# A change to a kernel

A Trainium2 kernel in raw Bass. Each change is traced through the code before it is run; then its result is given, and at the end why.

## The inputs

From the reference program:

~~~python
kernel_name = 'mk_adaln_ffn_d2_seqx_r8_7c649d'
~~~

The reference program's inputs, by name, type and shape:

~~~text
x: float32 [64, 32, 512]
cond_512: float32 [64, 64]
L0_cond_weights: float32 [4, 32, 32, 3]
L0_cond_biases: float32 [4, 32]
L0_cond_mod_w: float32 [4, 32, 64]
L0_cond_mod_b: float32 [4, 32]
L0_ffn_gate_w: float32 [16, 512]
L0_ffn_bias: float32 [16]
L0_ffn_Wg: float32 [16, 256, 512]
L0_ffn_Wu: float32 [16, 256, 512]
L0_ffn_Wd: float32 [16, 512, 256]
L0_ffn_Sg: float32 [256, 512]
L0_ffn_Su: float32 [256, 512]
L0_ffn_Sd: float32 [512, 256]
L1_cond_weights: float32 [4, 32, 32, 3]
L1_cond_biases: float32 [4, 32]
L1_cond_mod_w: float32 [4, 32, 64]
L1_cond_mod_b: float32 [4, 32]
L1_ffn_W_base: float32 [512, 512]
L1_ffn_b_base: float32 [512]
L1_ffn_W_gate: float32 [8, 512]
L1_ffn_A: float32 [8, 16, 512]
L1_ffn_B: float32 [8, 512, 16]
~~~

## The kernel

This version passes the check below. Parts that the changes do not touch are left out, as marked.

~~~python
import numpy as np
from contextlib import ExitStack
import concourse.bass as bass
import concourse.mybir as mybir
P = 128
B, C, L = 64, 32, 512
SPG = P // C
NG = B * C // P
STYLE, LAYERS, TAPS = 64, 4, 3
NTAP = 17
HC = L // P
E0, TOP0, I0 = 16, 4, 256
IC = I0 // P
E1, R1, TOP1 = 8, 16, 2
GU = 2 * I0
NA = E1 + E1 * R1
PACK = HC * (L + NA) + L
DOWN = HC * GU
NPACK = 1 + E0 + 1
# ... lines 20 to 23 left out
CONV_SCALE = 1.0 / float(np.sqrt(C * TAPS ** 2))
EPS = 1e-8
BLUR = 0.125
KM, K2, K1, K0 = 6, 8, 7, 9
# ... lines 28 to 34 stand in the diff
C_E = P
C_P = C_E + E0
# ... lines 37 to 39 left out
C_ONE = C_TRI + P
C_T = C_ONE + P
C_END = C_T + TILES
def build(nc, a, out):
    F, R, I, U = mybir.dt.float32, mybir.dt.float32r, mybir.dt.int32, mybir.dt.uint32
    ALU, ACT, AX = mybir.AluOpType, mybir.ActivationFunctionType, mybir.AxisListType
    ADD, SUB, MUL = ALU.add, ALU.subtract, ALU.mult
    ds = bass.ds
    ctx = ExitStack()
    with ctx:
        top = [nc.sbuf_base]
        def at(name, shape, dt, offset=None):
            size = int(np.prod(shape[1:])) * 4
            if offset is None:
                offset = (top[0] + 31) // 32 * 32
                top[0] = offset + size
            return nc.alloc_sbuf_tensor_at(name, shape, dt, offset=offset), offset
        def new(name, shape, dt=F):
            return at(name, shape, dt)[0]
        pack, pack_at = at("pack", [P, 4, 2, PACK], R)
        SLOT = 2 * PACK
# ... lines 61 to 64 left out
        A2 = new("A2", [P, 2, 2, K2, C], R)
        A1 = new("A1", [P, 2, 2, K1 * C], R)
        top[0] = max(top[0], slot3 + SLOT * 4)
        rawp, rawp_at = at("rawp", [P, 2, PACK], F)
        kernel0, kernel0_at = at("composite", [P, 2, 2, STEPS5, 2, 2 * PART2], R)
        raw1, _ = at("raw1", [P, PACK], F, kernel0_at)
        raws = [rawp[:, 0, :], raw1[:, :], rawp[:, 1, :]]
# ... lines 72 to 79 stand in the diff
        tin, tin_at = at("tin", [P, 2, L], F)
        sg, sg_at = at("sg", [P, 2, I0], F)
        z, z_at = at("z", [P, 2, I0], F)
        zT, zT_at = at("zT", [P, 2, 2, IC, P], R)
        ty = at("ty", [P, 2, L], F, crow_at)[0]
# ... lines 85 to 95 stand in the diff
        logit = new("logit", [P, 2, E0])
        tg = new("tg", [P, 2, E0])
# ... lines 98 to 107 left out
        picked = new("picked", [P, 2, E0])
        before = new("before", [P, E0])
# ... lines 110 to 115 stand in the diff
        plan = new("plan", [P, 10, E0])
        plani = new("plani", [P, 2, E0], I)
# ... lines 118 to 172 left out
        def both_ends(rows, u, n):
            flat, q = rows[:, :, :].rearrange("p u l -> p (u l)"), L - n
            cut, first = ((flat[:, 0:2 * q], 0), (flat[:, 2 * n:2 * L], L - 2 * n))[u]
            return cut.rearrange("p (e q) -> p e q", q=q)[:, :, first:first + n]
# ... lines 177 to 189 left out
        bank = [ctx.enter_context(nc.psum_tensor(f"bank{k}", [P, 512], F)) for k in range(8)]
        xtok = nc.dram_tensor("token_x", (NG * P, L), F).ap()
# ... lines 192 to 197 left out
        RANK = P
# ... lines 199 to 201 left out
        def hold(eng, semaphore, count):
            eng.wait_ge(semaphore, count)
            eng.nop(nofuse=True)
        def wait(eng, semaphore, count):
            eng.wait_ge(semaphore, count)
        def sem(name):
            return ctx.enter_context(nc.semaphore(name))
# ... lines 209 to 212 left out
        s_gate_in = sem("gate_in")
# ... lines 214 to 234 left out
        s_bias_step = sem("bias_steps")
# ... lines 236 to 243 left out
        s_edges = sem("edges_ready")
        s_blank1 = sem("ends_zeroed")
        s_ranked = sem("ranks_read")
        s_x0 = sem("x_loaded")
        s_x1 = [sem(f"x1_loaded{u}") for u in range(2)]
        s_xh = [sem(f"x_high{c}") for c in range(2)]
# ... lines 250 to 256 stand in the diff
        s_gate = [sem(f"gate_sums{c}") for c in range(2)]
        s_logit = sem("gate_logits")
        s_tanh = sem("gate_tanh")
        s_score = sem("score_steps")
        s_low = sem("low_rank_steps")
        s_saved = [sem(f"crow_saved{u}") for u in range(2)]
        s_hot = sem("one_hots")
        s_rank = sem("ranks")
# ... lines 265 to 274 left out
        s_raw = [sem(f"raw_pack_in{u}") for u in range(3)]
# ... lines 276 to 309 left out
        NB = NG // 2
# ... lines 311 to 325 left out
        def place_kernel(eng, c, g):
            u = g % 2
            if g > 1:
                eng.wait_ge(s_conv[c], g - 1)
            else:
                eng.wait_ge(s_blank, 1 + c)
            hold(eng, s_a0, NG * c + g + 1)
            for pair in range(2):
                for b in range(2):
                    src = compact(c, g)[(2 * pair + b) * C:(2 * pair + b + 1) * C, :]
                    for q in range(2):
                        first = (1 - q) * PART2
                        eng.dma_start(kernel0[64 * q + C * b:64 * q + C * b + C, u, pair, :, b, :].bitcast(F),
                                      src[:, first:first + STEPS5 * 2 * PART2]
                                      .rearrange("p (d n) -> p d n", d=STEPS5).bitcast(F))\
                           .then_inc(s_placed[c][u], 16)
        @block.sync
        def _(sp):
            sp.dma_start(vec[:, :, :, :], a["vecs"]).then_inc(s_setup_in[0], 16)
            sp.dma_start(styl[:, :], a["style_t"]).then_inc(s_setup_in[0], 16)
# ... lines 346 to 348 left out
            def both_phases(dst, rows, loaded):
                for q in range(2):
                    sp.dma_start(dst[64 * q:64 * q + 64, :, 0:L - q], rows.rearrange("(a p) l -> p a l", a=2)[:, :, q:L])\
                      .then_inc(loaded, 16)
            both_phases(xrow, a["x"][0], s_x0)
            by_row = a["x"].rearrange("g p l -> p g l")
            for e, cols in enumerate((slice(0, 7), slice(L - 7, L))):
# ... lines 356 to 362 stand in the diff
                sp.wait_ge(s_xl[0], g)
# ... lines 364 to 371 stand in the diff
                place_kernel(sp, 0, u)
            sp.wait_ge(s_fw[1], 1)
            sp.dma_start(fw1d, fw[1][:, :, :].rearrange("p k n -> p (k n)")).then_inc(s_fw_out, 16)
            for i in range(NB):
                for u in range(2):
# ... lines 377 to 390 stand in the diff
                for u in range(2):
                    load(i + 1, u, xtok, (2 * i + 2 + u) * P)
# ... lines 393 to 403 left out
            sp.wait_ge(s_pk, 2 * NPACK)
# ... lines 405 to 463 left out
        def a3_high(act, n):
# ... lines 465 to 468 left out
            for w in range(2):
                ins = act.activation(A3[:, 0, w, :], k3[:, c, :, :].rearrange("p m n -> p (m n)"), ACT.Copy,
                                     scale=scale_of(c, 2, 2 * (n % NB) + w))
# ... lines 472 to 480 left out
        def a1_high(act, n):
# ... lines 482 to 484 left out
            for w in range(2):
                ins = act.activation(A1[:, 0, w, :], bank[3][:, w * 256:w * 256 + K1 * C],
                                     ACT.Copy, scale=scale_of(c, 0, 2 * (n % NB) + w))
            ins.then_inc(s_a1h, 1)
        def a0_high(act, c, g):
# ... lines 490 to 492 left out
            act.activation(taps_of(c, g, 0), bank[4 + g % 2][:, 0:K0 * C], ACT.Copy,
                           scale=mod_s[:, c, 0, g:g + 1]).then_inc(s_a0h, 1)
        def x_rows(c, g):
            return xrow if c == 0 or g % 2 == 0 else xrow_b
        def x_high(act, c, g):
# ... lines 498 to 500 left out
            else:
                act.wait_ge(s_x1[u], 32 * (g // 2 + 1))
# ... lines 503 to 531 stand in the diff
            c = n // NB
            dve.wait_ge(s_a3h, n + 1)
# ... lines 534 to 537 left out
        def a2_low(dve, n):
            c = n // NB
            dve.wait_ge(s_a2h, n + 1)
            for w in range(2):
                flat = lambda p, w=w: A2[:, p, w, :, :].rearrange("p m n -> p (m n)")
                ins = lower(dve, flat(1), bank[2][:, w * 256:w * 256 + 256], scale_of(c, 1, 2 * (n % NB) + w), flat(0))
            ins.then_inc(s_a2, 1)
        def a1_low(dve, n):
            c = n // NB
            dve.wait_ge(s_a1h, n + 1)
            for w in range(2):
                lower(dve, A1[:, 1, w, :], bank[3][:, w * 256:w * 256 + K1 * C],
                      scale_of(c, 0, 2 * (n % NB) + w), A1[:, 0, w, :]).then_inc(s_a1, 1)
        def a0_low(dve, c, g):
            dve.wait_ge(s_a0h, c * NG + g + 1)
            lower(dve, taps_of(c, g, 1), bank[4 + g % 2][:, 0:K0 * C], mod_s[:, c, 0, g:g + 1],
                  taps_of(c, g, 0)).then_inc(s_a0, 1)
        def x_low(dve, c, g):
            u = g % 2
# ... lines 557 to 575 stand in the diff
            for lhs, rhs in terms:
                for p, q in PARTS:
                    mm = pe.matmul(dst, lhs(p), rhs(q), start=start and k == 0, stop=stop and k == n - 1)
                    k += 1
            return mm
        def products_into(pe, terms):
            n = len(terms) * len(PARTS)
            k = 0
            for dst, lhs, rhs in terms:
                for p, q in PARTS:
                    mm = pe.matmul(dst, lhs(p), rhs(q), start=k == 0, stop=k == n - 1, skip_group_check=True)
                    k += 1
            return mm
        def products_aside(pe, dst, terms):
            for n, (lhs, rhs) in enumerate(terms):
                pe.matmul(dst, lhs(0), rhs(slice(0, 2)), start=n == 0, stop=False)
                mm = pe.matmul(dst[:, 0, :], lhs(1), rhs(0), start=False, stop=n == len(terms) - 1)
# ... lines 593 to 602 left out
        def back1(pe, n):
# ... lines 604 to 606 left out
            both = bank[3][:, :].rearrange("p (w m n) -> p w m n", w=2, n=C)
# ... lines 608 to 610 left out
        def back0(pe, g):
# ... lines 612 to 615 left out
            products_into(pe, [(bank[4 + u][:, (2 - k) * C:(2 - k + K1) * C], lambda p, k=k: bt[c][:, p, k, :],
                                lambda q: A1[:, q, u, :]) for k in range(TAPS)]).then_inc(s_p0, 1)
        def apply(pe, c, g):
            u = g % 2
            pe.wait_ge(s_placed[c][u], 128 * (g // 2 + 1))
# ... lines 621 to 627 stand in the diff
                                lambda q, d=d: xin[:, u, q, pair, 2 * REACH - d:2 * REACH - d + PH])
                               for d in range(STEPS5)])
            mm.then_inc(s_conv[c], 1)
# ... lines 631 to 639 stand in the diff
            for k in range(3):
                for j in range(4):
                    mm = pe.transpose(bank[first + k][:, j * P:(j + 1) * P], fw[c][:, 4 * k + j, :], ident)
                mm.then_inc(s_turned[c], 1)
        def back_taps_high(act, c, first):
            for k in range(3):
                act.wait_ge(s_turned[c], k + 1)
                act.activation(bt[c][:, 0, 4 * k:4 * k + 4, :].rearrange("p k n -> p (k n)"), bank[first + k][:, :],
                               ACT.Copy).then_inc(s_bth[c], 1)
        def back_taps_low(dve, c, first):
            for k in range(3):
                dve.wait_ge(s_bth[c], k + 1)
                flat = lambda p: bt[c][:, p, 4 * k:4 * k + 4, :].rearrange("p k n -> p (k n)")
                dve.tensor_tensor(flat(1), bank[first + k][:, :], flat(0).bitcast(F), SUB).then_inc(s_bt[c], 1)
        def ends_sums(pe, j, stage):
            c, e = min(j, 1), (ends0 if j == 0 else ends1)
            f, G = (fw[0] if j == 0 else fw[2]), e["G"]
            two = lambda t, n: t[:, :].rearrange("p (e n) -> p e n", e=2, n=n * G)
            cut = lambda t, n, first, size: two(t, n)[:, :, first * G:(first + size) * G]
            to = lambda b, at_, size: bank[b][:, at_ * G:(at_ + 2 * size) * G].rearrange("p (e n) -> p e n", e=2)
# ... lines 660 to 675 left out
            for dst, parts in terms:
                for k, (n, rhs) in enumerate(parts):
                    mm = pe.matmul(dst, f[:, n, :], rhs, start=k == 0, stop=k == len(parts) - 1)
            mm.then_inc(s_ends, 1)
        def ends_evict(dve, link, j, stage):
            c, e = min(j, 1), (ends0 if j == 0 else ends1)
            G = e["G"]
            g0 = max(j - 1, 0) * G
            of = lambda v: v[:, c, g0:g0 + G]
# ... lines 685 to 689 left out
            if stage == 0:
                into(e["y"][:, 2 * G:14 * G], bank[6][:, 0:12 * G], 12, 0).then_inc(s_endsv, 1)
            elif stage == 1:
                for h in range(2):
                    link(into(e["u"][h][:, G:11 * G], bank[7][:, (12 * h + 1) * G:(12 * h + 11) * G], 10, 1))
                for h, at_ in ((0, 1), (1, 10)):
                    one = e["u"][h][:, at_ * G:(at_ + 1) * G]
                    ins = dve.scalar_tensor_tensor(out=one, in0=bia[:, c, 1, g0:g0 + G], scalar=-0.125, in1=one,
                                                   op0=MUL, op1=ADD)
                ins.then_inc(s_endsv, 1)
            elif stage == 2:
                for h in range(2):
                    link(into(e["v"][h][:, G:9 * G], bank[6][:, (12 + 8 * h) * G:(20 + 8 * h) * G], 8, 2))
                dve.tensor_tensor(e["e"][:, :], e["v"][0][:, :], e["v"][1][:, :], ADD)
                ends = lambda t, first, size: t[:, :].rearrange("p (e n) -> p e n", e=2)[:, :, first * G:(first + size) * G]
# ... lines 705 to 713 stand in the diff
            pe.matmul(bank[6 * c][:, 256 + stage * NG:256 + (stage + 1) * NG], rsum[:, c, stage, :], src,
                      start=True, stop=True).then_inc(s_bsum, 1)
        def bias_evict(dve, link, c, stage):
# ... lines 717 to 719 left out
            link(dve.scalar_tensor_tensor(out=v, in0=bank[6 * c][:, 256 + stage * NG:256 + (stage + 1) * NG], scalar=gain,
                                          in1=scl[:, c, stage + 1, :], op0=MUL, op1=MUL))
            if stage < 2:
                dve.scalar_tensor_tensor(out=v, in0=bia[:, c, stage + 1, :], scalar=2.0, in1=v,
                                         op0=MUL, op1=ADD).then_inc(s_bias_step, 1)
            else:
                dve.tensor_scalar(beta[:, c, :], v, vec[:, c, 1, 3:4], None, ADD).then_inc(s_bias_step, 1)
        def XT(u):
            return [(lambda p, j=j: xT[:, u, p, j, :]) for j in range(HC)]
        @block.scalar
        def _(act):
            def squares(c):
                act.wait_ge(s_setup_in[1 + c], 16)
                for lay, src in ((0, 0), (1, 12), (2, 6), (3, 9)):
                    ins = act.activation(csq[c][:, 3 * lay:3 * lay + 3, :], craw[c][:, src:src + 3, :], ACT.Square,
                                         scale=CONV_SCALE)
# ... lines 736 to 744 left out
            def gate_tanh(i):
                act.wait_ge(s_logit, i + 1)
                act.activation(tg[:, :, :], logit[:, :, :], ACT.Tanh, scale=0.5).then_inc(s_tanh, 1)
# ... lines 748 to 755 left out
            act.activation(warm[:, 0:1], ident[:, 0:1], ACT.Tanh)
# ... lines 757 to 768 stand in the diff
                conv_rows(act, 0, 2 * i)
# ... lines 770 to 779 left out
                    a0_high(act, 0, 2 * n + 1)
# ... lines 781 to 786 stand in the diff
                act.activation(xT[:, u, 0, :, :].rearrange("p c t -> p (c t)"), bank[6 + u][:, :], ACT.Copy)\
                   .then_inc(s_txh, 1)
            def zt_high(h, u):
                act.wait_ge(s_tzt, 2 * h + u + 1)
                act.activation(zT[:, u, 0, :, :].rearrange("p c t -> p (c t)"), bank[2 + u][:, 0:I0], ACT.Copy)\
# ... lines 792 to 795 left out
            def rows(h, u):
                act.wait_ge(s_tdn, 2 * h + u + 1)
                act.wait_ge(s_tys[u], 16 * h + 16)
                act.activation(ty[:, u, :], bank[4 + u][:, :], ACT.Copy).then_inc(s_ty, 1)
            for u in range(2):
                act.sem_inc(s_tys[u], 16)
            def save(h, u, dst, k):
                hold(act, s_ty, 2 * h + u + 1 + CREDIT)
                act.dma_start(dst[ds(k * P, P), :], ty[:, u, :]).then_inc(s_tys[u], 16)
# ... lines 805 to 835 left out
            def low_high(g):
                u = g % 2
                act.wait_ge(s_ht, g + 1)
                act.activation(hwT[:, u, 0, :], bank[2 + u][:, HT:HT + P], ACT.Copy).then_inc(s_hth, 1)
# ... lines 840 to 873 left out
        def _(pe):
            pe.wait_ge(s_setup_in[0], 48)
            sview = styl[:, :].rearrange("k (g b) -> k b g", b=SPG)
            def styles(c):
                if c:
                    pe.wait_ge(s_mod_in, 16)
                for layer in range(LAYERS):
                    for b in range(SPG):
                        mm = pe.matmul(bank[4 * c][:, layer * NG:(layer + 1) * NG], modT[:, c, layer, b, :],
                                       sview[:, b, :], start=b == 0, stop=b == SPG - 1)
                mm.then_inc(s_sty, 1)
            def demods(c):
                pe.wait_ge(s_sq, c + 1)
                for layer in range(LAYERS):
                    mm = pe.matmul(bank[7 - 2 * c][:, layer * NG:(layer + 1) * NG], csq[c][:, 3 * layer, :],
                                   dtmp[:, c, layer, :], start=True, stop=True)
                mm.then_inc(s_dsum, 1)
# ... lines 891 to 895 left out
            def gate(i, first=6):
                for u in range(2):
                    pe.wait_ge(s_xtl[0], 2 * i + u + 1)
# ... lines 899 to 901 left out
            def ranks(i, b, cols=(RANK, RANK + E0)):
                pe.wait_ge(s_hot, i + 1)
                for u in range(2):
                    dst = bank[b][:, cols[u]:cols[u] + E0]
                    pe.matmul(dst, con[:, C_TRI:C_TRI + P], picked[:, u, :], start=True, stop=False)
                    if u == 1:
                        pe.matmul(dst, con[:, C_ONE:C_ONE + P], picked[:, 0, :], start=False, stop=False)
                    mm = pe.matmul(dst, con[:, C_ONE:C_ONE + P], before[:, :], start=False, stop=True)
                mm.then_inc(s_rank, 1)
# ... lines 911 to 928 left out
            for i in range(NB):
                n = i + 1
                if n < NB:
                    if n == 1:
                        pe.wait_ge(s_bt[1], 3)
# ... lines 934 to 949 stand in the diff
                        turn_rows(pe, 0, 2 * i - 2 + u)
                if n < NB:
                    back0(pe, 2 * n)
                apply(pe, 0, 2 * i + 1)
                if i > 0:
# ... lines 955 to 963 stand in the diff
                ranks(NB - 1, LAST + 1)
# ... lines 965 to 969 left out
            def turn(h, u):
                pe.wait_ge(s_tx[u], 16 * h + 16)
                for j in range(HC):
                    mm = pe.transpose(bank[6 + u][:, j * P:(j + 1) * P], tin[:, u, j * P:(j + 1) * P], ident)
                mm.then_inc(s_txt, 1)
            def up(h, u, package, half):
                ready, where = package
                if half == 0:
                    hold(pe, s_pk, ready)
                    pe.wait_ge(s_txl, 2 * h + u + 1)
                js = range(HC // 2) if half == 0 else range(HC // 2, HC)
                mm = products(pe, bank[u][:, :],
                              [(XT(u)[j], lambda p, j=j: where(p, j * GU)) for j in js],
                              start=half == 0, stop=half == 1)
                if half == 1:
                    mm.then_inc(s_tup, 1)
            def turn_z(h, u):
                pe.wait_ge(s_tz, 2 * h + u + 1)
                for j in range(IC):
                    mm = pe.transpose(bank[2 + u][:, j * P:(j + 1) * P], z[:, u, j * P:(j + 1) * P], ident)
                mm.then_inc(s_tzt, 1)
# ... lines 991 to 997 left out
            def tiles(h0, n, package, between=()):
                def pair(i):
# ... lines 1000 to 1033 left out
            flat = pack[:, :, :, :].rearrange("p s h n -> p (s h n)")
            def chosen(k):
                number = pe.value_load(tab[0:1, 0, ds(k, 1)], min_val=1, max_val=E0)
# ... lines 1037 to 1039 left out
            pe.wait_ge(s_pk, 2 * NPACK)
            W1 = place(NPACK - 1)
            def low_rank(i):
                for u in range(2):
                    pe.wait_ge(s_xtl[1], 2 * i + u + 1)
# ... lines 1045 to 1047 left out
            def turn_low(i):
                for u in range(2):
                    pe.wait_ge(s_rw, 2 * i + u + 1)
                    pe.transpose(bank[2 + u][:, HT:HT + P], hw[:, u, :], ident).then_inc(s_ht, 1)
# ... lines 1052 to 1076 left out
            for i in range(NB + 1):
                if i == 0:
                    pe.wait_ge(s_pads, 2)
                if i - 1 in ENDS:
                    pe.wait_ge(s_edges, 1 + ENDS[i - 1])
# ... lines 1082 to 1109 left out
        def forward_taps(eng, c, link):
# ... lines 1111 to 1137 left out
            for b in range(SPG):
                rows = slice(b * C, (b + 1) * C)
# ... lines 1140 to 1148 left out
        def _(dve):
            count = [0]
            def link(ins):
                count[0] += 1
                ins.then_inc(s_chain, 1)
                dve.wait_ge(s_chain, count[0])
# ... lines 1155 to 1175 left out
            def styles(c):
# ... lines 1177 to 1182 left out
                tt(dtmp[:, c, :, :], mod_s[:, c, :, :], mod_s[:, c, :, :], MUL).then_inc(s_sq, 1)
# ... lines 1184 to 1188 left out
            def scales(c):
                dsum = dem[:, c, :, :].rearrange("p l g -> p (l g)")
                dve.wait_ge(s_dsum, c + 1)
                ts(dsum, bank[7 - 2 * c][:, 0:LAYERS * NG], EPS, None, ADD).then_inc(s_dvar, 1)
# ... lines 1193 to 1199 left out
                link(ts(r2, r2, -0.5, 1.5, MUL, ADD))
                link(tt(dsum, r2, root, MUL))
                into = [mod_s[:, c, 0, :], dem[:, c, 1, :], mod_s[:, c, 2, :], mod_s[:, c, 3, :]]
                outof = [dem[:, c, 0, :], mod_s[:, c, 1, :], dem[:, c, 2, :], dem[:, c, 3, :]]
                for lay in range(LAYERS - 1):
                    tt(scl[:, c, lay, :], outof[lay], into[lay + 1], MUL)
                    ts(bia[:, c, lay, :], into[lay + 1], vec[:, c, 1, lay:lay + 1], 2.0 if lay == 1 else 1.0, MUL, MUL)
                link(dve.tensor_copy(scl[:, c, 3, :], outof[3]))
                dve.tensor_copy(tg[:, c, 0:1], nil[:, :]).then_inc(s_scales, 1)
                dve.wait_ge(s_rsum, c + 1)
                dve.tensor_copy(logit[:, c, 0:1], nil[:, :]).then_inc(s_bias_step, 1)
            dve.wait_ge(s_setup_in[1], 16)
            forward_taps(dve, 0, link)
            square_sums(0)
            styles(0)
            tap_sums(0)
            scales(0)
            dve.sem_inc(s_slots, 1)
            STEPS = 12
            def late0(i):
                n = 0
                def step(ins, apart=False):
                    nonlocal n
                    n += 1
                    ins.then_inc(s_score, 1)
                    (hold if apart else wait)(dve, s_score, STEPS * i + n)
                shape = [P, 2, TOP0, E0]
                def gate_logits(first=6):
                    for u in range(2):
                        dve.wait_ge(s_gate[0], 2 * i + u + 1)
                        step(dve.tensor_copy(logit[:, u, :], bank[first + u][:, 0:E0]))
                        ins = tt(logit[:, u, :], logit[:, u, :], bank[first + u][:, E0:2 * E0], ADD)
                    ins.then_inc(s_logit, 1)
                def choose():
                    dve.wait_ge(s_tanh, i + 1)
                    step(ts(sc[:, :, :], tg[:, :, :], 0.5, 0.5, MUL, ADD))
                    step(tt(sc[:, :, :], sc[:, :, :], gbias[:, :].rearrange("p (a e) -> p a e", a=1)
                            .broadcast_to([P, 2, E0]), ADD), apart=True)
                    dve.max(m8[:, 0, :], sc[:, 0, :])
                    step(dve.max(m8[:, 1, :], sc[:, 1, :]), apart=True)
                    dve.max_index(i8[:, 0, :], m8[:, 0, :], sc[:, 0, :])
                    step(dve.max_index(i8[:, 1, :], m8[:, 1, :], sc[:, 1, :]))
                    step(dve.tensor_copy(itop[:, :, :], i8[:, :, :]), apart=True)
# ... lines 1243 to 1250 left out
                def place_rows(b, cols=(RANK, RANK + E0)):
# ... lines 1252 to 1254 left out
                    ins.then_inc(s_ranked, 1)
# ... lines 1256 to 1286 left out
            for u in range(2):
                a0_low(dve, 0, u)
# ... lines 1289 to 1295 stand in the diff
            routing = [late0(i) for i in range(NB)]
            for i in range(NB):
                n = i + 1
                logits, choose, _ = routing[i - 1]
                if n < NB:
                    a2_low(dve, n)
                if i == 0:
# ... lines 1303 to 1332 stand in the diff
            n_tiles, starts, t0, t1, inside = v[0], v[1], v[2], v[3], v[4]
            def plan_padding():
# ... lines 1335 to 1342 left out
                link(ts(t1, n_tiles, float(P), None, MUL))
                link(tt(inside, t0, t1, ALU.is_lt))
                link(tt(t0, t0, con[:, C_FIRST:C_FIRST + E0], ADD))
                link(tt(t0, t0, con[:, C_SP:C_SP + E0], SUB))
                link(tt(t0, t0, inside, MUL))
# ... lines 1348 to 1350 left out
            def plan_starts():
                src, dst, d = 0, 5, 1
                while d < E0:
                    dve.tensor_copy(plan[:, dst, 0:d], plan[:, src, 0:d])
                    link(tt(plan[:, dst, d:E0], plan[:, src, d:E0], plan[:, src, 0:E0 - d], ADD))
                    src, dst, d = dst, dst + 1, 2 * d
# ... lines 1357 to 1393 left out
            def xt_low(h, u):
                dve.wait_ge(s_txh, 2 * h + u + 1)
                tt(xT[:, u, 1, :, :].rearrange("p c t -> p (c t)"), bank[6 + u][:, :],
                   xT[:, u, 0, :, :].rearrange("p c t -> p (c t)").bitcast(F), SUB).then_inc(s_txl, 1)
            def zt_low(h, u):
                dve.wait_ge(s_tzh, 2 * h + u + 1)
                tt(zT[:, u, 1, :, :].rearrange("p c t -> p (c t)"), bank[2 + u][:, 0:I0],
                   zT[:, u, 0, :, :].rearrange("p c t -> p (c t)").bitcast(F), SUB).then_inc(s_tzl, 1)
            def gated(h, u):
                dve.wait_ge(s_tsg, 2 * h + u + 1)
                tt(z[:, u, :], bank[u][:, I0:GU], sg[:, u, :], MUL).then_inc(s_tz, 1)
            def tiles(h0, n, first=None, between=()):
                def pair(h):
# ... lines 1407 to 1439 left out
            def combine(g):
# ... lines 1441 to 1453 left out
                ts(byG(ends1["x"][g // PART][:, PART:15 * PART], 14, PART)[:, :, g % PART].rearrange("p (e n) -> p e n", e=2),
                   both_ends(csum, u, 7), mod_s[:, 1, 0, g:g + 1], None, MUL).then_inc(s_xends, 1)
            def late1(i):
                n = 0
                def step(ins, apart=False):
# ... lines 1459 to 1461 left out
                    (hold if apart else wait)(dve, s_low, LOW_STEPS * i + n)
                def largest():
# ... lines 1464 to 1469 left out
                    ts(lg[:, :, 1:2], lg[:, :, 0:1], -1.0, None, MUL).then_inc(s_lmax, 1)
# ... lines 1471 to 1526 left out
            for i in range(NB + 2):
                if i == 0:
                    ends_evict(dve, link, 1, 3)
                if 0 < i <= NB:
                    largest, likeliest, weigh, rank_low, _ = late1(i - 1)
                    for u in range(2):
# ... lines 1533 to 1540 stand in the diff
                if 0 < i <= NB:
# ... lines 1542 to 1548 left out
                    weigh()
                for g in SUMS.get(i, ()):
# ... lines 1551 to 1558 stand in the diff
                if i + 1 < NB:
                    x_low(dve, 1, 2 * i + 3)
        @block.gpsimd
        def _(pool):
            count = [0]
            def link(ins):
                count[0] += 1
                ins.then_inc(s_pchain, 1)
                pool.wait_ge(s_pchain, count[0])
            pool.memset(kernel0[:, :, :, :, :, :].rearrange("p u a d b n -> p (u a d b n)").bitcast(F), 0.0)\
                .then_inc(s_blank, 1)
# ... lines 1570 to 1582 stand in the diff
                pool.wait_ge(s_pk_hi, done[0])
                ins = pool.tensor_tensor(pack[:, place(m), 1, cols], raws[RAW[m]][:, cols],
                                         pack[:, place(m), 0, cols].bitcast(F), SUB)
                if ready:
                    ins.then_inc(s_pk, 2)
# ... lines 1588 to 1594 stand in the diff
                    split_piece(m, piece(n, 2), n == 1)
# ... lines 1596 to 1598 left out
            pool.wait_ge(s_edges, 1)
            pool.wait_ge(s_bias_step, 8)
# ... lines 1601 to 1613 left out
            def scatters(i):
                for u in range(2):
# ... lines 1616 to 1622 stand in the diff
                    g = 2 * i + u
                    hold(pool, s_pool_in[u], 16 * i + 16)
# ... lines 1625 to 1637 left out
            pool.wait_ge(s_conv[0], NG)
# ... lines 1639 to 1692 left out
def laid_out(x, cond_512, w):
# ... lines 1694 to 1708 left out
    vec = np.zeros((P, 2, 2, LAYERS), f)
# ... lines 1710 to 1717 left out
        for n, (layer, turned) in enumerate(((0, 1), (1, 0), (2, 1), (3, 1), (1, 1))):
# ... lines 1719 to 1724 left out
    def rows(m, chunks):
# ... lines 1726 to 1729 left out
    packs = np.zeros((NPACK, P, PACK), f)
# ... lines 1731 to 1755 left out
~~~

## The check

Each version is built for the chip and then run in the instruction-level simulator with its race detector on. The run must end, and the outputs must be finite and agree with the reference within bounds. A version can fail by a data race, a semaphore race, a deadlock, NaN or inf, wrong values, a read of memory that it has not written, or a refusal by the build. The simulator fills memory that was never written with NaN and refuses most reads of bytes that still belong to an earlier tile.

## Change 1, to the kernel above

~~~diff
--- before.py
+++ after.py
@@ -28,7 +28,6 @@
 REACH, PH = 2, L // 2
 XW = PH + 2 * REACH
 STEPS5 = 5
-INNER = PH - 3
 PART2 = 2 * C
 TAPROW = (K0 + 2) * PART2
 C_ID = 0
@@ -72,8 +71,9 @@
         A3 = new("A3", [P, 2, 2, KM * C], R)
         bt.append(new("back_taps1", [P, 2, 12, P], R))
         k3 = new("k3", [P, 2, KM, C])
-        edges = new("edges", [P, 2, 2, 3, NG])
+        edges_p = new("edges_p", [P, 2, 3, 2, NG])
         beta = new("beta", [P, 2, NG])
+        out_scale = new("out_scale", [P, 2, 2, 2, NG])
         xrow, xrow_at = at("xrow", [P, 2, L], F)
         crow, crow_at = at("crow", [P, 2, L], F)
         xT = new("xT", [P, 2, 2, HC, P], R)
@@ -85,11 +85,9 @@
         con, con_at = at("con", [P, C_END], F)
         ident = con[:, C_ID:C_ID + P]
         vec = new("vec", [P, 2, 2, LAYERS])
-        styl = new("styl", [STYLE, B])
         mod_s = new("mod_s", [P, 2, LAYERS, NG])
         scl = new("scl", [P, 2, LAYERS, NG])
         bia = new("bia", [P, 2, LAYERS, NG])
-        edge = new("edge", [P, 2, NG])
         gateF = new("gateF", [P, HC, E0])
         gateT = new("gateT", [P, 2, HC, E0], R)
         gbias = new("gbias", [P, E0])
@@ -110,6 +108,9 @@
         rank = new("rank", [P, 2, E0])
         slotf = new("slotf", [P, 2, TOP0])
         prow, prow_at = at("prow", [P, 2, L], F)
+        edges = [at("edges0", [P, 2, 3, NG], F, prow_at + 4 * LAYERS * NG * 4)[0],
+                 at("edges1", [P, 2, 3, NG], F, zT_at + 3 * 2 * P * 4)[0]]
+        styl = at("styl", [STYLE, B], F, prow_at + 8 * LAYERS * NG * 4)[0]
         dem = at("dem", [P, 2, LAYERS, NG], F, prow_at)[0]
         dtmp = at("dtmp", [P, 2, LAYERS, NG], F, prow_at + 2 * LAYERS * NG * 4)[0]
         counts = new("counts", [P, E0])
@@ -250,7 +251,9 @@
         s_xl = [sem(f"x_low{c}") for c in range(2)]
         s_conv = [sem(f"conv_bank{c}") for c in range(2)]
         s_crow = [sem(f"crow_ready{c}") for c in range(2)]
-        s_crowv = [sem(f"crow_second_half_ready{c}") for c in range(2)]
+        s_vec = [sem(f"out_scales{c}") for c in range(2)]
+        s_edge = sem("ends_summed")
+        s_inner = [sem(f"rows_inner{c}") for c in range(2)]
         s_xt = [sem(f"xt_bank{c}") for c in range(2)]
         s_xth = [sem(f"xt_high{c}") for c in range(2)]
         s_xtl = [sem(f"xt_low{c}") for c in range(2)]
@@ -356,7 +359,10 @@
                 sp.dma_start(x_ends[:, e, :, :], by_row[:, :, cols]).then_inc(s_ends_in, 16)
             sp.dma_start(craw[1][:, :, :], a["conv1"]).then_inc(s_setup_in[2], 16)
             sp.dma_start(modT[:, 1, :, :, :], a["mod_t"][:, 1, :, :, :]).then_inc(s_mod_in, 16)
-            sp.dma_start(gateF[:, :, :], a["gate_t"]).then_inc(s_gate_in, 16)
+            for p in range(2):
+                for v in range(2):
+                    sp.dma_start(gateF[64 * v:64 * v + 64, 2 * p:2 * p + 2, :], a["gate_t"][p::2, v::2, :])\
+                      .then_inc(s_gate_in, 16)
             sp.dma_start(gbias[:, :], a["gate_bias"]).then_inc(s_gate_in, 16)
             sp.dma_start(bb[:, :], a["base_bias"]).then_inc(s_gate_in, 16)
             def load_x(g):
@@ -364,8 +370,12 @@
                 both_phases(xrow, a["x"][g], s_x0)
             def keep_crow(g):
                 sp.wait_ge(s_crow[0], g + 1)
-                sp.wait_ge(s_crowv[0], g + 1)
-                sp.dma_start(xtok[g * P:(g + 1) * P, :], crow[:, g % 2, :]).then_inc(s_saved[g % 2], 16)
+                rows = xtok[g * P:(g + 1) * P, :].rearrange("(a b c) t -> b c a t", a=2, b=2)
+                for b in range(2):
+                    for p in range(2):
+                        k = (2 * b + p) * C
+                        sp.dma_start(rows[b, :, :, p * PH:(p + 1) * PH],
+                                     crow[k:k + C, g % 2, :].rearrange("c (a t) -> c a t", a=2)).then_inc(s_saved[g % 2], 16)
             load_x(1)
             load_x(2)
             for u in range(2):
@@ -377,14 +387,14 @@
                     if 2 * i + 3 + u < NG:
                         load_x(2 * i + 3 + u)
                     keep_crow(2 * i + u)
-                    if i + 1 < NB:
-                        place_kernel(sp, 0, 2 * i + 2 + u)
+                    if i + 1 < NB and u == 0:
+                        place_kernel(sp, 0, 2 * i + 2)
             def load(h, u, src, row, free=True):
                 if free:
                     sp.wait_ge(s_txt, 2 * h + u - 1)
                 sp.dma_start(tin[:, u, :], src[ds(row, P), :]).then_inc(s_tx[u], 16)
             for u in range(2):
-                sp.wait_ge(s_saved[u], 16 * NB)
+                sp.wait_ge(s_saved[u], 64 * NB)
             for u in range(2):
                 load(0, u, xtok, u * P, free=False)
             with sp.Fori(0, NG // 2 - 1) as i:
@@ -503,29 +513,45 @@
             if g > 1:
                 act.wait_ge(s_conv[c], g - 1)
             act.activation(xin[:, u, 0, :, REACH:REACH + PH], x_rows(c, g)[:, :, 0:L:2], ACT.Copy).then_inc(s_xh[c], 1)
-        def conv_pieces(c, g, b, move):
-            u = g % 2
+        def out_scales(act, c):
             for pair in range(2):
-                rows = slice((2 * pair + b) * C, (2 * pair + b + 1) * C)
-                for p in range(2):
-                    ins = move(crow[rows, u, 4 - p:4 - p + 2 * INNER - 1:2],
-                               bank[u][(2 * b + p) * C:(2 * b + p + 1) * C, pair * PH + 2 - p:pair * PH + 2 - p + INNER],
-                               scl[rows, c, 3, g:g + 1], beta[rows, c, g:g + 1])
-            return ins
+                for b in range(2):
+                    rows = slice((2 * pair + b) * C, (2 * pair + b + 1) * C)
+                    for p in range(2):
+                        to = slice((2 * b + p) * C, (2 * b + p + 1) * C)
+                        act.activation(out_scale[to, c, 0, pair, :], scl[rows, c, 3, :], ACT.Copy)
+                        ins = act.activation(out_scale[to, c, 1, pair, :], beta[rows, c, :], ACT.Copy)
+            ins.then_inc(s_vec[c], 1)
+            act.wait_ge(s_vec[c], 1)
         def conv_rows(act, c, g):
             u = g % 2
             act.wait_ge(s_conv[c], g + 1)
             act.wait_ge(s_edges, 1 if c == 0 else 2 + g // PART)
             if c == 0 and g > 1:
-                act.wait_ge(s_saved[u], 16 * (g // 2))
+                act.wait_ge(s_saved[u], 64 * (g // 2))
                 act.wait_ge(s_xt[0], g - 1)
-            conv_pieces(c, g, 0, lambda out_, in_, scale, bias: act.activation(out_, in_, ACT.Identity, scale=scale, bias=bias))
-            act.activation(both_ends(crow, u, 3), edges[:, c, :, :, g], ACT.Copy).then_inc(s_crow[c], 1)
+            halves = crow[:, u, :].rearrange("p (a t) -> p a t", a=2)
+            for pair in range(2):
+                ins = act.activation(halves[:, pair, 1:PH - 1], bank[u][:, pair * PH + 1:(pair + 1) * PH - 1], ACT.Identity,
+                                     scale=out_scale[:, c, 0, pair, g:g + 1], bias=out_scale[:, c, 1, pair, g:g + 1])
+            ins.then_inc(s_inner[c], 1)
+            act.activation(halves[:, :, 0:PH:PH - 1], edges_p[:, c, 0::2, :, g].rearrange("p e a -> p a e"), ACT.Copy)
+            act.wait_ge(s_inner[c], g + 1)
+            for b in range(2):
+                for p, at_ in ((0, 1), (1, PH - 2)):
+                    rows = slice((2 * b + p) * C, (2 * b + p + 1) * C)
+                    ins = act.activation(halves[rows, :, at_], edges_p[rows, c, 1, :, g], ACT.Copy)
+            ins.then_inc(s_crow[c], 1)
+        def by_phase(t, h):
+            return t[:, h::2, :].rearrange("k p (s n) -> k p s n", s=SPG)
+        def turned(u, h):
+            return bank[6 + u][:, h * 2 * P:(h + 1) * 2 * P].rearrange("k (s p n) -> k p s n", s=SPG, p=2)
         def xt_high_of(act, c, g):
             u = g % 2
             act.wait_ge(s_xt[c], g + 1)
-            act.activation(xT[:, u, 0, :, :].rearrange("p c t -> p (c t)"), bank[6 + u][:, :], ACT.Copy)\
-               .then_inc(s_xth[c], 1)
+            for h in range(2):
+                ins = act.activation(by_phase(xT[:, u, 0, :, :], h), turned(u, h), ACT.Copy)
+            ins.then_inc(s_xth[c], 1)
         def lower(dve, dst, src, scale, high):
             return dve.scalar_tensor_tensor(out=dst, in0=src, scalar=scale, in1=high.bitcast(F), op0=MUL, op1=SUB)
         def a3_low(dve, n):
@@ -557,19 +583,13 @@
             dve.wait_ge(s_xh[c], g + 1)
             part = lambda p: xin[:, u, p, :, REACH:REACH + PH]
             dve.tensor_tensor(part(1), x_rows(c, g)[:, :, 0:L:2], part(0).bitcast(F), SUB).then_inc(s_xl[c], 1)
-        def conv_rows_v(dve, c, g):
-            u = g % 2
-            dve.wait_ge(s_conv[c], g + 1)
-            if c == 0 and g > 1:
-                dve.wait_ge(s_saved[u], 16 * (g // 2))
-                dve.wait_ge(s_xt[0], g - 1)
-            conv_pieces(c, g, 1, lambda out_, in_, scale, bias: dve.tensor_scalar(out_, in_, scale, bias, MUL, ADD))\
-                .then_inc(s_crowv[c], 1)
         def xt_low_of(dve, c, g):
             u = g % 2
             dve.wait_ge(s_xth[c], g + 1)
-            flat = lambda p: xT[:, u, p, :, :].rearrange("p c t -> p (c t)")
-            dve.tensor_tensor(flat(1), bank[6 + u][:, :], flat(0).bitcast(F), SUB).then_inc(s_xtl[c], 1)
+            for h in range(2):
+                ins = dve.tensor_tensor(by_phase(xT[:, u, 1, :, :], h), turned(u, h),
+                                        by_phase(xT[:, u, 0, :, :], h).bitcast(F), SUB)
+            ins.then_inc(s_xtl[c], 1)
         def products(pe, dst, terms, start=True, stop=True):
             n = len(terms) * len(PARTS)
             k = 0
@@ -621,7 +641,6 @@
             pe.wait_ge(s_xl[c], g + 1)
             if g > 1:
                 pe.wait_ge(s_crow[c], g - 1)
-                pe.wait_ge(s_crowv[c], g - 1)
             for pair in range(2):
                 mm = products(pe, bank[u][:, pair * PH:(pair + 1) * PH],
                               [(lambda p, d=d: kernel0[:, u, pair, d, :, :].rearrange("k b n -> k (b n)")[:, p::2],
@@ -631,9 +650,10 @@
         def turn_rows(pe, c, g):
             u = g % 2
             pe.wait_ge(s_crow[c], g + 1)
-            pe.wait_ge(s_crowv[c], g + 1)
-            for j in range(HC):
-                mm = pe.transpose(bank[6 + u][:, j * P:(j + 1) * P], crow[:, u, j * P:(j + 1) * P], ident)
+            for h in range(2):
+                for pair in range(2):
+                    mm = pe.transpose(bank[6 + u][:, (2 * h + pair) * P:(2 * h + pair + 1) * P],
+                                      crow[:, u, (2 * pair + h) * P:(2 * pair + h + 1) * P], ident)
             mm.then_inc(s_xt[c], 1)
         def turn_taps(pe, c, first):
             pe.wait_ge(s_fw[c], 1)
@@ -705,9 +725,18 @@
                 dve.tensor_tensor(ends(e["o"], 0, 4), ends(e["v"][1], 0, 4), ends(e["v"][0], 1, 4), ADD)\
                    .then_inc(s_endsv, 1)
             else:
-                dst = edges[:, c, :, :, g0:g0 + G].rearrange("p e t g -> p (e t) g")
+                dst = edges[c][:, :, :, g0:g0 + G].rearrange("p e t g -> p (e t) g")
                 link(dve.tensor_tensor(dst, byG(bank[7][:, 24 * G:30 * G], 6, G), spread(scl[:, c, 3, g0:g0 + G], 6), MUL))
-                dve.tensor_scalar(dst, dst, vec[:, c, 1, 3:4], None, ADD).then_inc(s_edges, 1)
+                dve.tensor_scalar(dst, dst, vec[:, c, 1, 3:4], None, ADD).then_inc(s_edge, 1)
+                dve.wait_ge(s_edge, j + 1)
+                flat = edges[c][:, :, :, g0:g0 + G].rearrange("p e t g -> p (e t) g")
+                for pair in range(2):
+                    for b in range(2):
+                        rows = slice((2 * pair + b) * C, (2 * pair + b + 1) * C)
+                        for p in range(2):
+                            to = slice((2 * b + p) * C, (2 * b + p + 1) * C)
+                            ins = dve.tensor_copy(edges_p[to, c, :, pair, g0:g0 + G], flat[rows, p::2, :])
+                ins.then_inc(s_edges, 1)
         def bias_sums(pe, c, stage):
             pe.wait_ge(s_bias_step, 4 * c + stage + 1)
             src = bia[:, c, 0, :] if stage == 0 else bsum[:, stage - 1, c, :]
@@ -757,12 +786,16 @@
             for u in range(2):
                 a0_high(act, 0, u)
             back_taps_high(act, 1, 1)
+            act.wait_ge(s_bias_step, 5)
+            out_scales(act, 0)
             for i in range(NB):
                 n = i + 1
                 if n < NB:
                     a2_high(act, n)
                 if n + 1 < NB:
                     a3_high(act, n + 1)
+                if 0 < i < NB:
+                    place_kernel(act, 0, 2 * i + 1)
                 if n < NB:
                     x_high(act, 0, 2 * i + 2)
                     a1_high(act, n)
@@ -781,6 +814,7 @@
             for u in range(2):
                 xt_high_of(act, 0, NG - 2 + u)
             gate_tanh(NB - 1)
+            out_scales(act, 1)
             act.sem_inc(s_ty, CREDIT)
             def xt_high(h, u):
                 act.wait_ge(s_txt, 2 * h + u + 1)
@@ -934,16 +968,14 @@
                     back2(pe, n)
                 if i == 0:
                     bias_sums(pe, 1, 1)
-                if i > 1:
-                    ranks(i - 2, 3, (224, 480))
                 apply(pe, 0, 2 * i)
                 if i == 0:
                     bias_sums(pe, 1, 2)
                 if i == 1:
                     pe.wait_ge(s_bias_step, 8)
                 if n < NB:
-                    if i > 1:
-                        pe.wait_ge(s_ranked, i - 1)
+                    if i > 2:
+                        pe.wait_ge(s_ranked, i - 2)
                     back1(pe, n)
                 if i > 0:
                     for u in range(2):
@@ -955,9 +987,12 @@
                     gate(i - 1)
                 if n < NB:
                     back0(pe, 2 * n + 1)
-            ranks(NB - 2, 3, (224, 480))
+                if i > 1:
+                    ranks(i - 2, 3, (224, 480))
             for u in range(2):
                 turn_rows(pe, 0, NG - 2 + u)
+            pe.wait_ge(s_ranked, NB - 2)
+            ranks(NB - 2, 3, (224, 480))
             gate(NB - 1, LAST)
             def last_ranks():
                 pe.wait_ge(s_ty, CREDIT + 2)
@@ -1289,7 +1324,7 @@
             ends_evict(dve, link, 0, 3)
             back_taps_low(dve, 1, 1)
             bias_evict(dve, link, 1, 0)
-            dve.wait_ge(s_gate_in, 48)
+            dve.wait_ge(s_gate_in, 96)
             dve.tensor_copy(gateT[:, 0, :, :], gateF[:, :, :]).then_inc(s_zero, 1)
             dve.wait_ge(s_zero, 2)
             tt(gateT[:, 1, :, :], gateF[:, :, :], gateT[:, 0, :, :].bitcast(F), SUB)
@@ -1303,30 +1338,29 @@
                     bias_evict(dve, link, 1, 1)
                 if n + 1 < NB:
                     a3_low(dve, n + 1)
-                if i > 1:
-                    routing[i - 2][2](3, (224, 480))
+                if i > 2:
+                    routing[i - 3][2](3, (224, 480))
                 if n < NB:
                     x_low(dve, 0, 2 * i + 2)
                     if i == 0:
                         bias_evict(dve, link, 1, 2)
                     a1_low(dve, n)
-                conv_rows_v(dve, 0, 2 * i)
                 if i > 0:
                     for u in range(2):
                         xt_low_of(dve, 0, 2 * i - 2 + u)
                 if n < NB:
                     a0_low(dve, 0, 2 * n)
                     x_low(dve, 0, 2 * i + 3)
-                conv_rows_v(dve, 0, 2 * i + 1)
                 if i > 0:
                     logits()
                 if n < NB:
                     a0_low(dve, 0, 2 * n + 1)
                 if i > 0:
                     choose()
-            routing[NB - 2][2](3, (224, 480))
+            routing[NB - 3][2](3, (224, 480))
             for u in range(2):
                 xt_low_of(dve, 0, NG - 2 + u)
+            routing[NB - 2][2](3, (224, 480))
             last_logits, last_choose, last_place = routing[NB - 1]
             last_logits(LAST)
             v = [plan[:, k, :] for k in range(10)]
@@ -1533,8 +1567,6 @@
                         xt_low_of(dve, 1, 2 * i - 2 + u)
                 if i + 1 < NB:
                     x_low(dve, 1, 2 * i + 2)
-                if i < NB:
-                    conv_rows_v(dve, 1, 2 * i)
                 if i > 1:
                     for u in range(2):
                         late1(i - 2)[4](u)
@@ -1551,8 +1583,6 @@
                     combine(g)
                 if i in ENDS:
                     ends_evict(dve, link, ENDS[i], 3)
-                if i < NB:
-                    conv_rows_v(dve, 1, 2 * i + 1)
                 if 0 < i <= NB:
                     for u in range(2):
                         rank_low(u)
@@ -1570,13 +1600,22 @@
             pool.wait_ge(s_setup_in[2], 16)
             forward_taps(pool, 1, link)
             pool.wait_ge(s_dsum, 2)
-            def whole(number):
-                return a["packs"][number:number + 1, :, :].rearrange("a p n -> p (a n)")
             RAW = [0, 2, 0] + [m % 3 for m in range(3, NPACK)]
             EARLY_PACKS, PIECES = 3, 4
             done = [0]
             def load_pack(m):
-                pool.dma_start(raws[RAW[m]], whole(m)).then_inc(s_raw[RAW[m]], 16)
+                to, sections = raws[RAW[m]], [(0, L)]
+                if m == NPACK - 1:
+                    sections.append((HC * L, NA))
+                end = 0
+                for at_, n in sections:
+                    end = at_ + HC * n
+                    of = a["packs"][m, :, at_:end].rearrange("p (j n) -> p j n", n=n)
+                    for p in range(2):
+                        for v in range(2):
+                            pool.dma_start(to[64 * v:64 * v + 64, at_ + 2 * p * n:at_ + (2 * p + 2) * n]
+                                           .rearrange("r (h n) -> r h n", n=n), of[p::2, v::2, :]).then_inc(s_raw[RAW[m]], 16)
+                pool.dma_start(to[:, end:PACK], a["packs"][m, :, end:PACK]).then_inc(s_raw[RAW[m]], 16)
             def split_piece(m, cols, ready=False):
                 pool.tensor_copy(pack[:, place(m), 0, cols], raws[RAW[m]][:, cols]).then_inc(s_pk_hi, 1)
                 done[0] += 1
@@ -1588,7 +1627,7 @@
             def piece(n, pieces):
                 return slice(n * PACK // pieces, (n + 1) * PACK // pieces)
             def raw_in(m):
-                hold(pool, s_raw[RAW[m]], 16 * (RAW[:m].count(RAW[m]) + 1))
+                hold(pool, s_raw[RAW[m]], 80 * (RAW[:m].count(RAW[m]) + 1) + (64 if m == NPACK - 1 else 0))
             def split_pack(m):
                 raw_in(m)
                 for n in range(2):
@@ -1616,7 +1655,7 @@
                     g = 2 * i + u
                     if i:
                         hold(pool, s_scat[u], 16 * TOP0 * i)
-                    hold(pool, s_saved[u], 16 * i + 16)
+                    hold(pool, s_saved[u], 64 * i + 64)
                     pool.dma_start(prow[:, u, :], xtok[g * P:(g + 1) * P, :]).then_inc(s_pool_in[u], 16)
                 hold(pool, s_slots, i + 2)
                 for u in range(2):
~~~

### Trace

1. Hunks in order.
 - Constants: `INNER` goes.
 - SBUF: `edges_p` and `out_scale` are new. `edges0` and `styl` move into `prow`, `edges1` into `zT`, and `edge` goes.
 - Semaphores: `s_crowv` goes; `s_vec`, `s_edge` and `s_inner` come.
 - SP: gate load in four parts, `keep_crow` in four DMAs, layer 0's odd kernels from 3 on no longer placed here, save waits in 64s.
 - ACT helpers: `out_scales`, a phase-major `conv_rows`, and `by_phase`/`turned` for xT. `conv_rows_v` goes.
 - PE helpers: `apply` and `turn_rows` lose `s_crowv`; transposes are reordered.
 - `ends_evict`: copies into `edges_p`.
 - ACT stream: `out_scales` twice, plus `place_kernel(act, 0, 2*i+1)`.
 - PE stream: `ranks(i-2)` moves to the end of the trip, and the last one goes behind `turn_rows`.
 - DVE stream: gate wait 96, places one trip later.
 - Pool: packs in five or nine DMAs, counts of 80 and +64, saves in 64s.

2. Overlays in `prow`. `dem` is bytes 0..511, `dtmp` 512..1023, `edges0` 1024..1407 (2*3*16*4 = 384) and `styl` 2048..2303, of 4096. The first `prow` load holds on `s_saved[0]` at 64. That follows `s_crow`, which follows `s_edges`, which is raised by the last copy out of `edges0`. So `edges0` is dead by then. `edges1` takes bytes 3072..3455 of the 4096 in `zT`. Other tenants of `zT_at` stand in left-out lines, so nothing more is claimed there.

3. Edge columns. The flat index 0..5 means columns 0, 1, 2, 509, 510, 511. `p::2` gives phase 0 columns 0, 2, 510 (t = 0, 1, 255) and phase 1 columns 1, 509, 511 (t = 0, 254, 255). `0:PH:PH-1` is t = 0 and 255. The middle entry goes to `(0, 1), (1, PH - 2)`, which matches. The inner write covers t = 1..254, and `act.wait_ge(s_inner[c], g + 1)` stands between it and the overwrite.

4. Is feature order consistent? The transpose of block (pair, h) lands at columns (2h+pair)*128. `turned` splits 256 columns as s=4, p=2, n=32 from partition order (b, p, c), so chunk 2p+h of xT holds feature 2(128h+k)+p. With k = 64v+r this is chunk 2h+v, partition 2r+p of the weights, which is `[p::2, v::2]`. The packs use the same slices. `xtok` rows are phase-major too, so chunk j of `tin` agrees. `turned` has three free dims, which fits the three 3-D patterns the Trainium skill gives for tensor_tensor on its page on DVE scalar operands and state.

5. Counts. Gate: 4+2 DMAs = 96. Saves: 4*16 = 64 per row. Pack 17 uses RAW 2 after packs 1, 5, 8, 11, 14: 5*80+144 = 544, and the wait is 80*6+64 = 544. These agree.

6. `out_scales(act, 0)` waits for `s_bias_step` 5. Each layer contributes four increments, and the fifth in all is the one of `beta` for layer 0, so that is in. Layer 1 follows PE's wait for 8 at i == 1 through later PE results. The new operands are 32-partition blocks starting at 0/32/64/96.

7. Bank 3. In trip i, `ranks(i-2)` now follows `back0(2n+1)`, which needs the finished A1, so bank 3 has presumably been read out (the wait is in a left-out line). `back1` at i=3 waits for `s_ranked` 1, which is place 0 in DVE trip 3. At i=6 it waits for 4, which is place 3. After the loop, `s_ranked` 6 follows place 5. No cycle shows.

8. `ranks` also carried a wait, `pe.wait_ge(s_hot, i + 1)`, ahead of `turn_rows`. What did that protect? `gate(i-1)` in PE trip i fills banks 6 and 7. DVE reads them in `gate_logits`: `step(dve.tensor_copy(logit[:, u, :], bank[first + u][:, 0:E0]))`, then adds `bank[first + u][:, E0:2 * E0]`. The next `turn_rows` overwrites columns 0..511 of the same banks. `turn_rows` itself waits only for `s_crow[c]`.

9. Middle trip i=3. `turn_rows(4)` must follow logits(1), read in DVE trip 2. `back1(4)` stands before it and needs A2 of n=4. `a2_low(4)` opens DVE trip 3, after that read. The order survives through A2, if the left-out wait in `back1` is the one its operand requires.

10. Trip i=7. n = 8 = NB, so neither `back1` nor its waits run. Before `turn_rows(12)` PE passes only `apply(0, 14)`, which waits for placed 1024, `s_xl` 15 and `s_crow` 13. The placement needs `s_a0` 15, which is `a0_low(14)`; `x_low(14)` supplies `s_xl` 15. Both stand in DVE trip 6 before `logits()` for routing 5. `ranks(4)` at the end of PE trip 6 needs only `s_hot` 5. Nothing printed orders logits(5) before the rewrite of bank 6.

11. After the loop it is tighter. PE trip 7 ends with `gate(6)`, writing banks 6 and 7, then `ranks(5)`, which asks for `s_hot` 6, from choose(5) in DVE trip 6. Then `turn_rows(pe, 0, 14)` wants `s_crow[0]` 15. That comes from `conv_rows(0, 14)`, whose product `apply(0, 14)` stands early in trip 7. DVE's `last` in-loop read, logits(6), can only begin once `s_gate[0]` reaches 13 and then 14. PE can write bank 6 columns 0:128 while DVE reads columns 0:32 of it.

12. Could another edge reach PE there? `pe.wait_ge(s_ranked, NB - 2)` and `ranks(NB - 2)`, which wants `s_hot` 7, both now stand after the two `turn_rows`. In the old order `ranks(NB - 2)` stood in front. `turn_rows(15)` wants `s_crow` 16 from ACT, whose `conv_rows(15)` has no wait on logits(6). So no edge exists. The PSUM page of the Trainium skill says a TensorE write and a VectorE read of one bank and quadrant at once is a collision that the chip does not arbitrate.

13. Remaining place: `place_kernel(act, 0, 2*i+1)` needs `s_a0` 2i+2 from the previous DVE trip and `s_conv` 2i from the previous PE trip. Both are reachable, so no deadlock shows.

14. Weighing. Layout, counts and edge columns hold. The fault is the lost order between DVE's logit reads of banks 6/7 and PE's next transposes, at trip 7 and, almost back to back, after the loop. Stale or overwritten logits would be a later effect. The forecast is that the race detector reports a data race on these banks first.

Verdict before the run: it fails with a data race (chance of passing: 8 in 100).

### Result

The version deadlocked.

~~~text
DeadlockException: Deadlock detected!
simulate(): machine quiescent with 12 timeline(s) still parked — deadlock:
  Core 0: DVE waits for an instruction of its own.
  The program has branches, so an instruction said to be still to come may never run.
  Core 0: DVE is stuck at I-6236 (TensorTensor, kernel.py:1266): score_steps (Sem181) is 9 and must be >= 13. DVE I-6238 (TensorCopy, kernel.py:1265) would add 1, but comes 1 instruction after this wait, on the same engine; 86 more instructions would add to it.
  Core 0: ACT is stuck at I-1200 (Activation, kernel.py:776): gate_logits (Sem179) is 1 and must be >= 2. DVE I-6240 (TensorTensor, kernel.py:1266) would add 1, but comes 2 instructions after I-6236, where DVE is stuck; 6 more instructions would add to it.
  Core 0: SP is stuck at I-296 (DMACopy, kernel.py:354): x_low0 (Sem160) is 8 and must be >= 9. DVE I-6284 (TensorT
~~~

## Trying a fix

DVE stops in `gate_logits` (line 1266): `score_steps` is 9, 13 needed. `step` waits for `STEPS * i + n`; with `STEPS = 12` the first step of `late0(1)` wants 13, so all 12 of `late0(0)` must precede it. The change moved `routing[0][2]` to trip 3, behind the logits of trip 2; likely it carries the missing 3 steps. ACT (`gate_logits` 1 of 2) and SP (`x_low0` 8 of 9) wait behind DVE. With `STEPS * i + n` kept, a repair must place token group i-2 before logits and choice of i-1. Renumbering alone would likely let `choose` overwrite the single `picked` before `ranks` reads it. Hence `ranks` returns before `apply` and places return one trip earlier, at the loop's end too. Its `s_hot` wait also closes the bank 6/7 race of steps 8 to 12.

~~~diff
--- before.py
+++ after.py
@@ -969,4 +969,6 @@
                 if i == 0:
                     bias_sums(pe, 1, 1)
+                if i > 1:
+                    ranks(i - 2, 3, (224, 480))
                 apply(pe, 0, 2 * i)
                 if i == 0:
@@ -975,6 +977,6 @@
                     pe.wait_ge(s_bias_step, 8)
                 if n < NB:
-                    if i > 2:
-                        pe.wait_ge(s_ranked, i - 2)
+                    if i > 1:
+                        pe.wait_ge(s_ranked, i - 1)
                     back1(pe, n)
                 if i > 0:
@@ -988,10 +990,7 @@
                 if n < NB:
                     back0(pe, 2 * n + 1)
-                if i > 1:
-                    ranks(i - 2, 3, (224, 480))
+            ranks(NB - 2, 3, (224, 480))
             for u in range(2):
                 turn_rows(pe, 0, NG - 2 + u)
-            pe.wait_ge(s_ranked, NB - 2)
-            ranks(NB - 2, 3, (224, 480))
             gate(NB - 1, LAST)
             def last_ranks():
@@ -1339,6 +1338,6 @@
                 if n + 1 < NB:
                     a3_low(dve, n + 1)
-                if i > 2:
-                    routing[i - 3][2](3, (224, 480))
+                if i > 1:
+                    routing[i - 2][2](3, (224, 480))
                 if n < NB:
                     x_low(dve, 0, 2 * i + 2)
@@ -1358,8 +1357,7 @@
                 if i > 0:
                     choose()
-            routing[NB - 3][2](3, (224, 480))
+            routing[NB - 2][2](3, (224, 480))
             for u in range(2):
                 xt_low_of(dve, 0, NG - 2 + u)
-            routing[NB - 2][2](3, (224, 480))
             last_logits, last_choose, last_place = routing[NB - 1]
             last_logits(LAST)
~~~

Steps 1 to 12 of each group again precede step 13, so the wait is met. `ranks` again asks for `s_hot` before the next `turn_rows`, and `back1` asks for the place that has read bank 3. The odd kernels that ACT now places need only results of the previous trip, so no cycle appears. The phase-major layout, the overlays and the DMA counts stay as changed; a second fault there, especially in `zT`, is the main risk. Chance of passing: 77 in 100.

The patched version passed the check.

The patched version passed; it was not run on a chip. The run confirms the full schedule, not each hunk. The patch cures the wait but gives up the deferral of `ranks` and the places. "missing 3 steps", itself a guess at left-out lines, is false: `score_steps` already counts the first step of logits(1), whose wait follows it, so 8 preceded it and 4 were missing. `LOW_STEPS * i + n` counts the same way but needed no mending here.

## Why change 1 failed

The change moved place(0) to DVE trip 3, behind logits(1) in trip 2, and in that order the absolute step count in `late0` deadlocks DVE. The rule comes from `step`, which waits for `STEPS * i + n` with `STEPS = 12`: routing i-1 must have issued all twelve steps before routing i starts.

The passing kernel kept that order, because trip 2 ran `routing[i - 2][2]`, which is place(0), before `logits()` of routing 1. The steps of a place stand in left-out lines. That they are the missing four is inferred from the count of 9 and from the pass once the place was moved back.

A chip would hang too: the code makes the wait unsatisfiable, and the Trainium skill's page on debugging hangs names such waits as a cause.

The trace in hindsight. Step 7 went wrong. It placed "place 0 in DVE trip 3", compared only `s_ranked`, and ended "No cycle shows". It never visited `(hold if apart else wait)(dve, s_score, STEPS * i + n)`, though the three closures of one routing share that `n`. Setting `STEPS = 12` beside the new order logits(0), choose(0), logits(1) asks who supplies count 12 by trip 2. Step 13 then repeated that no deadlock shows, and step 14 forecast a data race as the first report. No step asked whether choose(i-1) rewrites the single `picked` before the deferred `ranks(i-2)` reads it. The writes of `picked` are left out, so this hazard is likely but not shown.

Steps 8 to 12 named a second fault: transposes into banks 6 and 7 without an order behind DVE's logit reads. In the passing kernel, `ranks` with its `s_hot` wait stood in front and protected them. The patched version puts it back there. The deadlock in trip 2 comes before either place where the trace put the race, so no run shows the race, and the argument for it rests in part on left-out lines.

To carry over. When a block that steps a shared semaphore is moved past another block's steps, recompute every absolute wait target such as `STEPS * i + n` in the new issue order. Check too that single-copy buffers are not rewritten before the moved block reads them.
